# A change to a kernel

A Trainium2 kernel in Tile for eight cores. Each change is traced through the code before it is run; then its result is given, and at the end why.

## The inputs

From the reference program:

~~~python
kernel_name = 'mk_prb_d1_jaxref_r8_d7edf2'
_drawn_inputs = setup_float32
def setup_float32(seed: int=0):
    np.random.seed(seed)
    _w = jnp.asarray
    def _L0_attn_setup():
        import jax, jax.numpy as jnp
        import numpy as np
        B, S, E, H = (2, 256, 256, 16)
        D = E // H
        NEG = -1e+30
        def alibi_slopes(n_heads):
            return jnp.asarray(2.0 ** (-8.0 * np.arange(1, n_heads + 1) / n_heads), dtype=jnp.float32)
        key = jax.random.key(0)
        ks = jax.random.split(key, 5)
        sc = 0.02
        return {'x': jax.random.normal(ks[0], (B, S, E), dtype=jnp.float32), 'Wq': jax.random.normal(ks[1], (E, E), dtype=jnp.float32) * sc, 'Wk': jax.random.normal(ks[2], (E, E), dtype=jnp.float32) * sc, 'Wv': jax.random.normal(ks[3], (E, E), dtype=jnp.float32) * sc, 'Wo': jax.random.normal(ks[4], (E, E), dtype=jnp.float32) * sc, 'bo': jnp.zeros((E,), dtype=jnp.float32)}
    _L0_attn_in = _L0_attn_setup()
    def _L0_ffn_setup():
        import jax, jax.numpy as jnp
        import numpy as np
        TOP_K = 2
        key = jax.random.key(0)
        ks = jax.random.split(key, 4)
        G, S, F, E, H = (4, 256, 256, 8, 256)
        return {'x': jax.random.normal(ks[0], (G, S, F), dtype=jnp.float32), 'router_logits': jax.random.normal(ks[1], (F, E), dtype=jnp.float32) * 0.02, 'gating_einsum': jax.random.normal(ks[2], (E, 2, H, F), dtype=jnp.float32) * 0.02, 'linear': jax.random.normal(ks[3], (E, H, F), dtype=jnp.float32) * 0.02, 'per_expert_scale': jnp.ones((E,), dtype=jnp.float32), 'router_scale': jnp.ones((F,), dtype=jnp.float32)}
    _L0_ffn_in = _L0_ffn_setup()
    _d = {'L0_attn_x': _L0_attn_in['x'], 'L0_attn_Wq': _L0_attn_in['Wq'], 'L0_attn_Wk': _L0_attn_in['Wk'], 'L0_attn_Wv': _L0_attn_in['Wv'], 'L0_attn_Wo': _L0_attn_in['Wo'], 'L0_attn_bo': _L0_attn_in['bo'], 'L0_ffn_router_logits': _L0_ffn_in['router_logits'], 'L0_ffn_gating_einsum': _L0_ffn_in['gating_einsum'], 'L0_ffn_linear': _L0_ffn_in['linear'], 'L0_ffn_per_expert_scale': _L0_ffn_in['per_expert_scale'], 'L0_ffn_router_scale': _L0_ffn_in['router_scale']}
    _x0 = _d['L0_attn_x']
    _d['L0_attn_x'] = jax.random.normal(jax.random.fold_in(jax.random.key(0), 1), (4, 1024, 256), dtype=_x0.dtype)
    del _x0
    return _d
def setup_float32(seed=0):
    import zlib
    import numpy as np
    out = dict(_drawn_inputs(seed))
    spreads = {'L0_attn_bo': (0.0, 0.1),
     'L0_ffn_per_expert_scale': (1.0, 0.6),
     'L0_ffn_router_scale': (1.0, 0.6)}
    factors = {'L0_attn_Wq': 8.0,
     'L0_attn_Wk': 8.0,
     'L0_attn_Wv': 3.573,
     'L0_attn_Wo': 3.581,
     'L0_ffn_router_logits': 5.078,
     'L0_ffn_gating_einsum': 4.379,
     'L0_ffn_linear': 4.382}
    for name, (base, spread) in spreads.items():
        noise = np.random.default_rng([zlib.crc32(name.encode()), seed]).standard_normal(out[name].shape)
        drawn = base * np.exp(spread * noise) if base else spread * noise
        out[name] = jnp.asarray(drawn.astype(out[name].dtype))
    for name, factor in factors.items():
        out[name] = (out[name] * factor).astype(out[name].dtype)
    return out
def setup_inputs():
    return {k: jnp.asarray(v).astype(jnp.bfloat16) for k, v in setup_float32(0).items()}
~~~

## The kernel

This version passes the check below.

~~~python
import numpy as np
import ml_dtypes
import concourse.bass as bass
from concourse import mybir
BF = mybir.dt.bfloat16
F32 = mybir.dt.float32
ACT = mybir.ActivationFunctionType
OP = mybir.AluOpType
AX = mybir.AxisListType
PE = mybir.EngineType.PE
ACTE = mybir.EngineType.Activation
NH = 16
NSTEEP = 4
LAST = 3
TOK = np.concatenate([np.arange(0, 128, 2), np.arange(1, 128, 2)])
def input_shard_spec():
    return {"L0_attn_x": (("core_a", "core_b"), None, None)}
def _alibi_factors():
    a = 2.0 ** (-8.0 * np.arange(1, NH + 1) / NH) / 4.0
    tok = (np.arange(8)[None, :] * 128 + TOK[:, None]).astype(np.float64)
    f = np.zeros((128, 8, 28), np.float32)
    for h in range(NSTEEP):
        for v in range(4):
            f[:, :, h * 4 + v] = np.exp(np.minimum(a[h] * (tok - (256 * v + 128)), 60.0))
    for h in range(NSTEEP, NH):
        f[:, :, 12 + h] = np.exp(a[h] * (tok - 512))
    return f
def _masks():
    m = np.zeros((2, 128, 64), np.float32)
    for par in range(2):
        m[par] = TOK[:, None] <= 2 * np.arange(64)[None, :] + par
    return np.concatenate([m, m], axis=2).astype(ml_dtypes.bfloat16)
def _relative():
    tok = (np.arange(8)[:, None] * 128 + TOK[None, :]).reshape(-1)
    r = tok[None, None, :] - 768.0 - 2 * np.arange(128)[None, :, None] - np.arange(2)[:, None, None]
    return np.where(r <= 0, r, -1e30).astype(np.float32)
def _slot(h, j):
    return h * 4 + j if h < NSTEEP else 12 + h
def kernel(tc, ins, outs):
    nc = tc.nc
    out = outs[0]
    x = ins["L0_attn_x"]
    rm = np.stack([(np.arange(128) % 32) < 16, (np.arange(128) % 32) >= 16], axis=1).astype(np.float32)
    c32 = np.concatenate([_alibi_factors().reshape(128, 224), np.tile(np.arange(8.0), (128, 1)), rm], axis=1)
    c32_dram = nc.inline_tensor(np.ascontiguousarray(c32, dtype=np.float32), name="consts32")
    m_dram = nc.inline_tensor(_masks(), name="causal_m")
    c16 = np.eye(128).astype(ml_dtypes.bfloat16)
    i_dram = nc.inline_tensor(c16, name="ident_c")
    rel_dram = nc.inline_tensor(_relative(), name="alibi_rel")
    w_scr = nc.dram_tensor("w_scr", (8, 512), BF)
    with tc.sbuf_pool(name="sb", bufs=1) as sb, tc.sbuf_pool(name="work", bufs=2) as wk, \
            tc.psum_pool(name="psS", bufs=3) as psS, tc.psum_pool(name="psG", bufs=1) as psG, \
            tc.psum_pool(name="psC", bufs=1) as psC:
        DVE = mybir.EngineType.DVE
        manual = tc.manual_schedule()
        manual.__enter__()
        xn_ = sb.tile([128, 8, 256], BF, name="xnat")
        xv = x[0].rearrange("(c p two) e -> p c two e", p=128, two=2)
        def load_x(eng, c):
            eng.dma_start(out=xn_[:, 2 * c:2 * c + 2, :], in_=xv[:, c])
        load_x(nc.sync, 0)
        load_x(nc.scalar, 1)
        load_x(nc.scalar, 3)
        load_x(nc.sync, 2)
        eps_t = sb.tile([128, 2], F32, name="eps_t")
        zer = sb.tile([128, 512], BF, name="zer")
        nc.vector.memset(zer[:], 0.0)
        nc.vector.memset(eps_t[:, 0:1], 1e-5)
        nc.vector.memset(eps_t[:, 1:2], 256e-11)
        nc.scalar.preload_act_table_set("natural_log_exp_and_others")
        ones = sb.tile([128, 128], BF, name="ones")
        c16t = sb.tile([128, 128], BF, name="c16t")
        nc.sync.dma_start(out=c16t[:], in_=i_dram[:, :])
        ident = c16t[:, 0:128]
        wk_ = sb.tile([128, 2, 256], BF, name="wkk")
        wq_ = sb.tile([128, 2, 256], BF, name="wqq")
        wv_ = sb.tile([128, 2, 256], BF, name="wvv")
        wo_ = sb.tile([128, 2, 256], BF, name="woo")
        def load_w(t_, n):
            nc.sync.dma_start(out=t_[:], in_=ins[n].rearrange("(k p) d -> p k d", p=128))
        load_w(wk_, "L0_attn_Wk")
        load_w(wq_, "L0_attn_Wq")
        par = nc.partition_id(engines=[mybir.EngineType.SP, DVE]) % 2
        c32t = sb.tile([128, 234], F32, name="c32t")
        nc.sync.dma_start(out=c32t[:], in_=c32_dram[:, :])
        load_w(wv_, "L0_attn_Wv")
        ff = c32t[:, 0:224].rearrange("p (t s) -> p t s", t=8)
        iota8 = c32t[:, 224:232]
        rmask = c32t[:, 232:234]
        msk = sb.tile([128, 128], BF, name="msk")
        nc.sync.dma_start(out=msk[:], in_=m_dram[bass.ds(par, 1)].rearrange("o p j -> (o p) j"))
        wr = sb.tile([128, 2, 8], BF, name="wr")
        nc.gpsimd.dma_start(out=wr[:], in_=ins["L0_ffn_router_logits"].rearrange("(k p) e -> p k e", p=128))
        rs = sb.tile([128, 2, 1], BF, name="rs")
        nc.gpsimd.dma_start(out=rs[:], in_=ins["L0_ffn_router_scale"].rearrange("(k p o) -> p k o", p=128, o=1))
        pes = sb.tile([128, 8], BF, name="pes")
        nc.gpsimd.dma_start(out=pes[:], in_=ins["L0_ffn_per_expert_scale"][:].partition_broadcast(128))
        xrT = sb.tile([128, 2, 1024], BF, name="xrT")
        for h in range(2):
            nc.sync.dma_start_transpose(out=xrT[:, :, 512 * h:512 * h + 512], in_=x[0, 512 * h:512 * h + 512, :])
        wg = sb.tile([128, 8, 2, 512], BF, name="wg")
        ge = ins["L0_ffn_gating_einsum"]
        def load_gates(e):
            nc.sync.dma_start_transpose(out=wg[:, e], in_=ge[e].rearrange("two h f -> (two h) f"))
        for e in range(5):
            load_gates(e)
        pwarm = psS.tile([128, 1024], F32, name="pwarm", tag="S")
        for i in range(9):
            nc.tensor.matmul(pwarm[:, 0:512], zer[:, 0:128], zer[:], start=True, stop=True)
        PB = {0: [sb.tile([128, 1024], BF, name=f"P0_{i}") for i in range(4)],
              1: [sb.tile([128, 1024], BF, name=f"P1_{i}") for i in range(8)],
              2: [sb.tile([128, 1024], BF, name=f"P2_{i}") for i in range(6)]}
        Vf_ = sb.tile([128, 8, 520], BF, name="V")
        V = Vf_[:, :, 0:504].rearrange("p t (s d) -> p t s d", d=18)
        nc.gpsimd.memset(ones[:], 1.0)
        for b in PB[0]:
            nc.gpsimd.memset(b[:].rearrange("p (a c) -> p a c", c=256)[:, :, 0:64], 0.0)
        nc.gpsimd.memset(Vf_[:, 2:8, 0:288], 0.0)
        nc.gpsimd.memset(Vf_[:, :, 504:520], 0.0)
        st6 = sb.tile([128, 8, 6], F32, name="st6")
        mv = sb.tile([128, 8, 2], F32, name="mv")
        sd = sb.tile([128, 8], F32, name="sd")
        srt = sb.tile([128, 8], F32, name="srt")
        xnn = sb.tile([128, 8, 256], BF, name="xnn")
        xT = sb.tile([128, 2, 1024], BF, name="xT")
        xoT = sb.tile([128, 2, 512], BF, name="xoT")
        KT = sb.tile([128, 2, 1024], BF, name="KT")
        KR = sb.tile([128, 2, 1024], BF, name="KR")
        QT = sb.tile([128, 2, 2, 512], BF, name="QT")
        QR = sb.tile([128, 2, 2, 512], BF, name="QR")
        def stats(c):
            a, b = 2 * c, 2 * c + 1
            nc.vector.bn_stats(st6[:, a, :], xn_[:, a, :])
            nc.vector.bn_stats(st6[:, b, :], xn_[:, b, :])
            nc.vector.bn_aggr(mv[:, a, :], st6[:, a, :])
            nc.vector.bn_aggr(mv[:, b, :], st6[:, b, :])
        def rstd(c):
            cs = slice(2 * c, 2 * c + 2)
            nc.scalar.activation(sd[:, cs], mv[:, cs, 1], ACT.Ln, bias=eps_t[:, 0:1])
            nc.scalar.activation(sd[:, cs], sd[:, cs], ACT.Exp, scale=-0.5)
        def lnorm(c):
            for t in (2 * c, 2 * c + 1):
                nc.vector.tensor_scalar(xnn[:, t, :], xn_[:, t, :], mv[:, t, 0:1], sd[:, t:t + 1], OP.subtract, OP.mult)
        pts = {}
        def trans(c):
            if c % 2:
                pt = psS.tile([128, 2, 1024], BF, name="pt1", tag="S")[:, :, 0:256]
            else:
                pt = psG.tile([128, 2, 256], BF, name="pt", tag="g")[:]
            pts[c] = pt
            for t in range(2):
                for k in range(2):
                    nc.tensor.transpose(pt[:, k].rearrange("p (s t i) -> p t s i", t=2, i=64)[:, t], xnn[:, 2 * c + t, k * 128:k * 128 + 128], ident)
        def trans_out(c):
            nc.scalar.activation(xT[:, :, 256 * c:256 * c + 256], pts[c], ACT.Copy)
        def own(c):
            nc.vector.tensor_copy(
                xoT[:, :, 128 * c:128 * c + 128].rearrange("p k (t i) -> p k t i", i=64),
                xT[:, :, 256 * c:256 * c + 256].rearrange("p k (t i) -> p k t i", i=128)[:, :, :, bass.ds(par * 64, 64)])
        pks, pqs = {}, {}
        def heat(dst, n):
            for _ in range(n):
                nc.tensor.matmul(dst, zer[:, 0:128], zer[:], start=True, stop=True, skip_group_check=True)
        def k_mm(c, hot=0):
            if c < 2:
                pk = psS.tile([128, 1024], F32, name="pk", tag="S")[:, 0:512]
            else:
                pk = psG.tile([128, 512], F32, name="pk3", tag="g")[:]
            pks[c] = pk
            heat(pk, hot)
            for g in range(2):
                for k in range(2):
                    nc.tensor.matmul(pk[:, g * 256:(g + 1) * 256], wk_[:, k, g * 128:(g + 1) * 128], xT[:, k, 256 * c:256 * c + 256], start=(k == 0), stop=(k == 1), skip_group_check=True)
        def q_mm(c):
            cs = slice(128 * c, 128 * c + 128)
            w = 128 if c < 2 else 256
            if c < 3:
                pqs[c] = (psG if c == 2 else psC).tile([128, 2, w], F32, name="pq", tag="g" if c == 2 else "c")
            pq = pqs[min(c, 2)][:, :, 128 * (c // 3):128 * (c // 3) + 128]
            for g in range(2):
                for k in range(2):
                    nc.tensor.matmul(pq[:, g], wq_[:, k, g * 128:(g + 1) * 128], xoT[:, k, cs], start=(k == 0), stop=(k == 1), skip_group_check=True)
        def q_out(c):
            w = 128 if c < 2 else 256
            nc.vector.tensor_tensor(
                QT[:, :, :, 128 * c:128 * c + w], pqs[c][:].unsqueeze(2).broadcast_to((128, 2, 2, w)),
                rmask.unsqueeze(1).unsqueeze(3).broadcast_to((128, 2, 2, w)), OP.mult)
        def k_out(c):
            pk = pks[c].rearrange("p (g n) -> p g n", g=2)
            if c < 2:
                nc.scalar.activation(KT[:, :, 256 * c:256 * c + 256], pk, ACT.Copy)
            else:
                nc.vector.tensor_copy(KT[:, :, 256 * c:256 * c + 256], pk)
        def vals(c, hot=0):
            pv = (psG if c else psC).tile([128, 2, 256], F32, name="pv", tag="g" if c else "c")
            heat(pv[:].rearrange("p u n -> p (u n)"), hot)
            for u in range(2):
                t = 2 * c + u
                for k in range(2):
                    nc.tensor.matmul(pv[:, u, :], xT[:, k, t * 128:(t + 1) * 128], wv_[:, k], start=(k == 0), stop=(k == 1), skip_group_check=True)
            nc.vector.tensor_tensor(
                V[:, 2 * c:2 * c + 2, 16:28, 0:16], pv[:, :, 64:256].rearrange("p t (h d) -> p t h d", d=16),
                ff[:, 2 * c:2 * c + 2, 16:28].unsqueeze(3).broadcast_to((128, 2, 12, 16)), OP.mult)
            for u in range(2):
                t = 2 * c + u
                nc.vector.tensor_tensor(
                    V[:, t, 0:16, 0:16].rearrange("p (h v) d -> p h v d", v=4)[:, :, c:4],
                    pv[:, u, 0:64].rearrange("p (h d) -> p h d", d=16).unsqueeze(2).broadcast_to((128, 4, 4 - c, 16)),
                    ff[:, t, 0:16].rearrange("p (h v) -> p h v", v=4)[:, :, c:4].unsqueeze(3).broadcast_to((128, 4, 4 - c, 16)), OP.mult)
        wr2 = sb.tile([128, 2, 2, 8], BF, name="wr2")
        lg = sb.tile([128, 4, 8], F32, name="lg")
        mx = sb.tile([128, 4, 8], F32, name="mx")
        th = sb.tile([128, 4], F32, name="th")
        w_bf = sb.tile([128, 8, 4], BF, name="w_bf")
        rsf = sb.tile([128, 2], F32, name="rsf")
        wrf = sb.tile([128, 2, 8], F32, name="wrf")
        cm = sb.tile([128, 8], F32, name="cm")
        def split_weights():
            nc.gpsimd.tensor_copy(wr2[:, :, 0], wrf[:])
            nc.gpsimd.tensor_tensor(wr2[:, :, 1], wrf[:], wr2[:, :, 0], OP.subtract)
        def router_weights():
            pcs = psG.tile([128, 2, 8], F32, name="pcs", tag="g")
            for k in range(2):
                nc.tensor.matmul(pcs[:], ones[:], wr2[:, k], start=(k == 0), stop=(k == 1))
            nc.vector.tensor_reduce(cm[:], pcs[:].rearrange("p two e -> p e two"), AX.X, OP.add)
            nc.vector.scalar_tensor_tensor(wrf[:], cm[:].unsqueeze(1).broadcast_to((128, 2, 8)), -1.0 / 256, wrf[:], OP.mult, OP.add)
            split_weights()
        oh = sb.tile([128, 2, 4, 8], F32, name="oh")
        pr = sb.tile([128, 2, 4], F32, name="pr")
        def router():
            pl = psG.tile([128, 4, 2, 2, 8], F32, name="pl", tag="g")
            for t in range(8):
                for k in range(2):
                    nc.tensor.matmul(pl[:, t // 2, t % 2], xrT[:, k, 256 * (t // 2) + t % 2:256 * (t // 2) + 256:2], wr2[:, k], start=(k == 0), stop=(k == 1), skip_group_check=True)
            lga = sb.tile([128, 4, 16], F32, name="lga")
            nc.vector.tensor_reduce(lga[:].rearrange("p c (t e) -> p c t e", e=8), pl[:].rearrange("p c t two e -> p c t e two"), AX.X, OP.add)
            nc.vector.tensor_copy(lg[:], lga[:, :, bass.ds(par * 8, 8)])
        def router_top():
            ix = sb.tile([128, 4, 8], mybir.dt.uint32, name="ix")
            for t in range(4):
                nc.vector.max(mx[:, t], lg[:, t])
            for t in range(4):
                nc.vector.max_index(ix[:, t], mx[:, t], lg[:, t])
            nc.vector.tensor_tensor(th[:], mx[:, :, 0], mx[:, :, 1], OP.subtract)
            nc.vector.tensor_tensor(th[:], th[:], srt[:].rearrange("p (c two) -> p c two", two=2)[:, :, bass.ds(par, 1)].rearrange("p c o -> p (c o)"), OP.mult)
            ixf = sb.tile([128, 4, 2], F32, name="ixf")
            nc.vector.tensor_copy(ixf[:], ix[:, :, 0:2])
            for s in range(2):
                nc.vector.tensor_tensor(oh[:, s], ixf[:, :, s].unsqueeze(2).broadcast_to((128, 4, 8)), iota8.unsqueeze(1).broadcast_to((128, 4, 8)), OP.is_equal)
        def router_gates():
            nc.scalar.activation(pr[:, 1], th[:], ACT.Exp, scale=-1.0)
        def router_out():
            nc.vector.tensor_scalar(pr[:, 0], pr[:, 1], 1.0, None, OP.add)
            nc.vector.reciprocal(pr[:, 0], pr[:, 0])
            nc.vector.tensor_tensor(pr[:, 1], pr[:, 1], pr[:, 0], OP.mult)
            nc.vector.tensor_tensor(oh[:], oh[:], pr[:].unsqueeze(3).broadcast_to((128, 2, 4, 8)), OP.mult)
            nc.vector.tensor_tensor(oh[:, 0], oh[:, 0], oh[:, 1], OP.add)
            nc.vector.tensor_tensor(w_bf[:].rearrange("p e c -> p c e"), oh[:, 0], pes[:].unsqueeze(1).broadcast_to((128, 4, 8)), OP.mult)
        wb = sb.tile([128, 8, 512], BF, name="wb")
        def weights_out():
            pw = psG.tile([32, 128], BF, name="pw", tag="g")
            nc.tensor.transpose(pw[:], w_bf[:].rearrange("p e c -> p (e c)"), ident)
            wT = sb.tile([32, 128], BF, name="wT")
            nc.vector.tensor_copy(wT[:], pw[:])
            nc.sync.dma_start(out=w_scr[:, :].rearrange("e (c n) -> (e c) n", n=128), in_=wT[:])
        def wb_load():
            for q in range(2):
                nc.sync.dma_start(out=wb[:, 4 * q:4 * q + 4], in_=w_scr[4 * q:4 * q + 4, :].partition_broadcast(128))
        gg = sb.tile([128, 16, 512], BF, name="gg")
        hh = sb.tile([128, 16, 512], BF, name="hh")
        def gate_half(u, half, direct=False):
            e, m = u // 2, u % 2
            c0 = 256 * half + 128 * m
            pg = psG.tile([128, 512], F32, name="pg", tag="g")
            for k in range(2):
                nc.tensor.matmul(pg[:], wg[:, e, k, c0:c0 + 128], xoT[:, k], start=(k == 0), stop=(k == 1))
            if half:
                nc.vector.tensor_tensor(hh[:, u], pg[:], wb[:, e], OP.mult)
                if direct:
                    nc.vector.tensor_tensor(hh[:, u], hh[:, u], gg[:, u], OP.mult)
            elif direct:
                nc.scalar.activation(gg[:, u], pg[:], ACT.Gelu_apprx_tanh)
            else:
                nc.vector.tensor_copy(gg[:, u], pg[:])
        def gelu_batch(a, b, eng):
            nc.scalar.activation(gg[:, a:b], gg[:, a:b], ACT.Gelu_apprx_tanh)
            eng.tensor_tensor(hh[:, a:b], hh[:, a:b], gg[:, a:b], OP.mult)
        pca = sb.tile([128, 4, 16, 18], F32, name="pca")
        good = sb.tile([128, 4], F32, name="good")
        every = [sb.tile([128, 8, 256], BF, name=f"every{j}") for j in range(4)]
        fin = [sb.tile([128, 256], BF, name=f"fin{j}") for j in range(4)]
        outv = out.rearrange("b (j p two) f -> j p b (two f)", p=128, two=2)
        count = {0: 0, 1: 0, 2: 0}
        def s_pair(j, pair, hot=0):
            w = (256, 512, 768, 1024)[j]
            tiles_, streams = [], []
            for heads in pair:
                ps = psS.tile([128, 1024], F32, name="ps", tag="S")
                if not tiles_:
                    heat(ps[:, 0:512], hot)
                tiles_.append(ps)
                banks = ([], [])
                for i, h in enumerate(heads):
                    b = i * w
                    for t in [2 * j + 1, 2 * j] + list(range(2 * j)):
                        o, q0 = b + 256 + 128 * t, 128 * j
                        if t == 2 * j:
                            o = b + 128
                        elif t > 2 * j:
                            o, q0 = b + 64, 128 * j + 64
                        banks[o // 512].append((ps, h, t, o, q0))
                streams += banks
            for i in range(max(map(len, streams))):
                for q in streams:
                    for ps, h, t, o, q0 in q[i:i + 1]:
                        n = 128 * (j + 1) - q0
                        g, qd, hp = h // 8, (h % 8) // 2, h % 2
                        kk, qq = KT, QT
                        if j >= 2 and o >= 512:
                            kk, qq, qd = KR, QR, (qd + 2) % 4
                        r = slice(32 * qd, 32 * qd + 32)
                        nc.tensor.matmul(ps[:, o:o + n], kk[r, g, t * 128:(t + 1) * 128], qq[r, g, hp, q0:q0 + n], start=True, stop=True, skip_group_check=True)
            return tiles_
        def s_exp(j, heads, ps, eng):
            kind = min(j, 2)
            P = PB[kind][count[kind] % len(PB[kind])]
            count[kind] += 1
            w = (256, 512, 768, 1024)[j]
            nh = len(heads)
            Pv = P[:, 0:nh * w].rearrange("p (a b) -> p a b", b=w)
            Sv = ps[:, 0:nh * w].rearrange("p (a b) -> p a b", b=w)
            nc.scalar.activation(Pv[:, :, 64:w], Sv[:, :, 64:w], ACT.Exp, scale=0.25)
            eng.tensor_tensor(Pv[:, :, 64:192], Pv[:, :, 64:192], msk[:].unsqueeze(1).broadcast_to((128, nh, 128)), OP.mult)
            return P
        st = {}
        def start_acc(j):
            pc = psC.tile([128, 16, 32], F32, name="pc", tag="c")
            nc.tensor.matmul(pc[:].rearrange("p h d -> p (h d)"), zer[:, 0:128], zer[:], start=True, stop=False, skip_group_check=True)
            st[j] = pc
        def pv_tile(j, heads, P):
            if j not in st:
                start_acc(j)
            w = (256, 512, 768, 1024)[j]
            for i, h in enumerate(heads):
                for t in range(2 * j + 2):
                    o = i * w + (256 + 128 * t if t < 2 * j else 128 if t == 2 * j else 0)
                    nc.tensor.matmul(st[j][:, h, :], P[:, o:o + 128], Vf_[:, t, 18 * _slot(h, j):18 * _slot(h, j) + 32], start=False, stop=(t == 2 * j + 1), skip_group_check=True)
        def norm(j):
            pc = st[j]
            if j != LAST:
                nc.vector.tensor_copy(pca[:, j], pc[:, :, 0:18])
                src = pca[:, j]
            else:
                src = pc[:]
            rc = wk.tile([128, 16], F32, name="rc")
            nc.vector.reciprocal(rc[:], src[:, :, 16])
            cn = wk.tile([128, 16, 16], BF, name="cn", bufs=4)
            nc.vector.tensor_tensor(cn[:], src[:, :, 0:16], rc[:].unsqueeze(2).broadcast_to((128, 16, 16)), OP.mult)
            if j == LAST:
                nc.vector.tensor_copy(pca[:, j, :, 16:18], pc[:, :, 16:18])
            return cn
        def check(j):
            ok = wk.tile([128, 3, 16], F32, name="ok")
            nc.vector.tensor_scalar(ok[:, 0], pca[:, j, :, 16], 1e-25, None, OP.is_ge)
            nc.vector.tensor_scalar(ok[:, 1], pca[:, j, :, 16], 1e30, None, OP.is_le)
            nc.vector.scalar_tensor_tensor(ok[:, 2], pca[:, j, :, 16], 1e30, pca[:, j, :, 17], OP.mult, OP.is_ge)
            nc.vector.tensor_reduce(good[:, j:j + 1], ok[:], AX.XY, OP.min)
        pos = {}
        def down(j, q):
            if q == 0:
                pos[j] = psG.tile([128, 256], F32, name="po", tag="g")
            for u in range(4 * q, 4 * q + 4):
                nc.tensor.matmul(pos[j][:], hh[:, u, j * 128:(j + 1) * 128], lin[:, u // 2, u % 2], start=(u == 0), stop=False, skip_group_check=True)
        cTs = {}
        def ctx_t(*js):
            pt = psC.tile([128, len(js), 2, 128], BF, name="ptc", tag="c")
            for i, j in enumerate(js):
                for k in range(2):
                    nc.tensor.transpose(pt[:, i, k], norms[j][:, 8 * k:8 * k + 8].rearrange("p h d -> p (h d)"), ident)
            cT = wk.tile([128, len(js), 2, 128], BF, name="cT", tag=f"cT{len(js)}")
            nc.vector.tensor_copy(cT[:], pt[:])
            for i, j in enumerate(js):
                cTs[j] = cT[:, i]
        def finish(j, cc, again=False):
            po = pos[j]
            for k in range(2):
                nc.tensor.matmul(po[:], cTs[j][:, k], wo_[:, k], start=False, stop=(k == 1), skip_group_check=True)
            nc.vector.tensor_tensor(fin[j][:, 0:256], po[:], xb[:, j], OP.add)
            cc.remote_dma_broadcast_einops(every[j][:], fin[j][:], remote_sem=cc.sems[j], repeat="R p f -> S p R f")
        def store(j, cc):
            cc.wait_inc(cc.sems[j], 16, acquire=[every[j][:]])
            nc.sync.dma_start(out=outv[j], in_=every[j][:].rearrange("p (b two) f -> p b (two f)", two=2))
        flags = sb.tile([128, 8, 2], BF, name="flags")
        mine = sb.tile([128, 2], BF, name="mine")
        nc.vector.memset(mine[:], 1.0)
        pairs = [(0, [[8 * g + 4 * i + q for q in range(4)] for i in range(2)]) for g in range(2)]
        pairs += [(1, [[8 * g + hp + 4 * i, 8 * g + hp + 4 * i + 2] for i in range(2)]) for g in range(2) for hp in range(2)]
        for j in (2, 3):
            pairs += [(j, [[8 * g + 4 * i + hp], [8 * g + 4 * i + hp + 2]]) for g in range(2) for i in range(2) for hp in range(2)]
        lin = sb.tile([128, 8, 2, 256], BF, name="lin")
        xo = sb.tile([128, 4, 256], BF, name="xown")
        bo_b = sb.tile([128, 256], BF, name="bo_b")
        xb = sb.tile([128, 4, 256], F32, name="xb")
        xov = x[0].rearrange("(j p two) e -> two p j e", two=2, p=128)
        pend, norms = [], {}
        def pv_one(i):
            n, Ps = pend[0]
            j, pair = pairs[n]
            pv_tile(j, pair[i], Ps[i])
            if i == 1:
                pend.pop(0)
                if n + 1 == len(pairs) or pairs[n + 1][0] != j:
                    norms[j] = norm(j)
        after = {}
        def at(n, half, f, *a):
            after.setdefault((n, half), []).append(lambda: f(*a))
        def run(n, half):
            for f in after.get((n, half), []):
                f()
        def pair_s(n, hot=0):
            j, pair = pairs[n]
            eng = nc.vector if n == len(pairs) - 1 else nc.gpsimd
            pend.append((n, [s_exp(j, heads, ps, eng) for heads, ps in zip(pair, s_pair(j, pair, hot))]))
        def pair_step(n):
            pair_s(n)
            run(n, -1)
            ready = len(pend) > 1
            if ready:
                pv_one(0)
            run(n, 0)
            if ready:
                pv_one(1)
            run(n, 1)
        def late_loads():
            for e in range(5, 8):
                load_gates(e)
            nc.sync.dma_start(out=wo_[:], in_=ins["L0_attn_Wo"].rearrange("(k p) d -> p k d", p=128))
            nc.sync.dma_start(out=xo[:], in_=xov[bass.ds(par, 1)].rearrange("o p j e -> (o p) j e"))
            nc.sync.dma_start(out=bo_b[:], in_=ins["L0_attn_bo"][:].partition_broadcast(128))
        def roll_k():
            nc.sync.dma_start(out=KR[0:64], in_=KT[64:128])
            nc.sync.dma_start(out=KR[64:128], in_=KT[0:64])
        def roll_q():
            nc.sync.dma_start(out=QR[0:64, :, :, 256:512], in_=QT[64:128, :, :, 256:512])
            nc.sync.dma_start(out=QR[64:128, :, :, 256:512], in_=QT[0:64, :, :, 256:512])
        NA = 4
        def mid():
            def direct(i):
                u = NA + i
                big = psS.tile([128, 1024], F32, name="pgs", tag="S")
                pgs = [big[:, 0:512], big[:, 512:1024]]
                e, m = u // 2, u % 2
                for half in range(2):
                    c0 = 256 * half + 128 * m
                    for k in range(2):
                        nc.tensor.matmul(pgs[half], wg[:, e, k, c0:c0 + 128], xoT[:, k], start=(k == 0), stop=(k == 1))
                nc.scalar.activation(gg[:, u], pgs[0], ACT.Gelu_apprx_tanh)
                nc.vector.tensor_tensor(hh[:, u], pgs[1], wb[:, e], OP.mult)
                (nc.gpsimd if i in (2, 5, 7, 9) else nc.vector).tensor_tensor(hh[:, u], hh[:, u], gg[:, u], OP.mult)
            for i in range(12):
                direct(i)
                if i < 2:
                    pv_one(i)
                if i == 3:
                    ctx_t(0, 1, 2)
                if i in (1, 4):
                    gelu_batch(*((0, 2), (2, 4))[i // 4], nc.gpsimd)
        def prep():
            nc.gpsimd.tensor_copy(rsf[:], rs[:, :, 0])
            for k in range(2):
                nc.gpsimd.tensor_scalar(wrf[:, k], wr[:, k], rsf[:, k:k + 1], None, OP.mult)
            split_weights()
        def pv_pair():
            pv_one(0)
            pv_one(1)
        stats(0)
        rstd(0)
        stats(1)
        rstd(1)
        prep()
        nc.gpsimd.memset(V[:, :, :, 17], 1.0)
        for b in PB[1]:
            nc.gpsimd.memset(b[:].rearrange("p (a c) -> p a c", c=512)[:, :, 0:64], 0.0)
        for b in PB[2]:
            nc.gpsimd.memset(b[:, 0:64], 0.0)
        lnorm(0)
        trans(0)
        trans_out(0)
        lnorm(1)
        trans(1)
        trans_out(1)
        stats(2)
        own(0)
        k_mm(0)
        q_mm(0)
        own(1)
        k_out(0)
        q_out(0)
        rstd(2)
        lnorm(2)
        k_mm(1)
        q_mm(1)
        pair_s(0)
        q_out(1)
        k_out(1)
        stats(3)
        router_weights()
        rstd(3)
        trans(2)
        trans_out(2)
        lnorm(3)
        own(2)
        vals(0)
        nc.scalar.activation(srt[:], mv[:, :, 1], ACT.Ln, scale=256.0 * (1 + 1e-6), bias=eps_t[:, 1:2])
        nc.scalar.activation(srt[:], srt[:], ACT.Exp, scale=-0.5)
        nc.gpsimd.tensor_copy(V[:, :, :, 16], ff)
        pair_s(1)
        k_mm(2)
        trans(3)
        trans_out(3)
        k_out(2)
        pair_s(2)
        own(3)
        pv_pair()
        k_mm(3)
        k_out(3)
        roll_k()
        pair_s(3)
        q_mm(2)
        q_mm(3)
        q_out(2)
        roll_q()
        late_loads()
        pv_pair()
        vals(1)
        pair_s(4)
        router()
        router_top()
        pv_pair()
        pair_s(5)
        router_gates()
        vals(2)
        pv_pair()
        pair_s(6)
        router_out()
        pv_pair()
        gate_half(0, 0)
        pair_s(7)
        weights_out()
        wb_load()
        nc.sync.dma_start(out=lin[:], in_=ins["L0_ffn_linear"].rearrange("e (k p) f -> p e k f", p=128))
        pv_pair()
        vals(3)
        pv_pair()
        gate_half(1, 0)
        for u in range(2, 4):
            at(8 + u - 2, 0, gate_half, u, 0)
        for u in range(4):
            at(10 + u, 0, gate_half, u, 1)
        for j in range(4):
            at(10 + j, 1, lambda j=j: nc.gpsimd.tensor_tensor(xb[:, j], xo[:, j], bo_b[:], OP.add))
        for n in range(8, 14):
            pair_step(n)
        with tc.collective(replica_groups=[list(range(8))], shared_outs=[e_[:] for e_ in every] + [flags[:]], sems=5) as cc:
            for j in range(4):
                for q in range(4):
                    at(14 + 2 * j + q // 2, q % 2, down, j, q)
                if j < 3:
                    at(14 + 2 * j + 1, 1, finish, j, cc)
                    at(17 + j, 0, check, j)
            mid()
            for n in range(14, 22):
                pair_step(n)
            pv_one(0)
            pv_one(1)
            ctx_t(3)
            check(3)
            nc.vector.tensor_reduce(mine[:, 0:1], good[:], AX.X, OP.min)
            cc.remote_dma_broadcast_einops(flags[:], mine[:], remote_sem=cc.sems[4], repeat="R p f -> S p R f")
            finish(3, cc)
            for j in range(4):
                store(j, cc)
            cc.wait_inc(cc.sems[4], 16, acquire=[flags[:]])
        manual.__exit__(None, None, None)
        pf = psG.tile([1, 8], F32, name="pf", tag="g")
        nc.tensor.matmul(pf[:], ones[:, 0:1], flags[:, :, 0], start=True, stop=True)
        flag = sb.tile([1, 1], F32, name="flag")
        nc.vector.tensor_reduce(flag[:], pf[:], AX.X, OP.add)
        flagi = sb.tile([1, 1], mybir.dt.int32, name="flagi")
        nc.vector.tensor_copy(flagi[:], flag[:])
        fv = nc.values_load(flagi[0:1, 0:1], min_val=0, max_val=1024)
        with tc.If(fv < 1024):
            rel = sb.tile([128, 1024], F32, name="rel")
            nc.sync.dma_start(out=rel[:], in_=rel_dram[bass.ds(par, 1)].rearrange("o p j -> (o p) j"))
            Vf = sb.tile([128, 8, 16, 18], BF, name="Vf")
            nc.gpsimd.memset(Vf[:], 1.0)
            for t in range(8):
                pv = psG.tile([128, 256], F32, name="pvf", tag="g")
                for k in range(2):
                    nc.tensor.matmul(pv[:], xT[:, k, t * 128:(t + 1) * 128], wv_[:, k], start=(k == 0), stop=(k == 1))
                nc.vector.tensor_copy(Vf[:, t, :, 0:16], pv[:].rearrange("p (h d) -> p h d", d=16))
            with tc.collective(replica_groups=[list(range(8))], shared_outs=[e_[:] for e_ in every], sems=4) as cc:
                for j in range(4):
                    start_acc(j)
                    n = 256 * (j + 1)
                    for h in range(16):
                        g, hp = h // 8, h % 2
                        r = slice(16 * (h % 8 - hp), 16 * (h % 8 - hp) + 32)
                        ps = psS.tile([128, 1024], F32, name="psf", tag="S")
                        for c in range(0, n, 512):
                            m = min(512, n - c)
                            nc.tensor.matmul(ps[:, c:c + m], QT[r, g, hp, 128 * j:128 * j + 128], KT[r, g, c:c + m], start=True, stop=True)
                        sc = wk.tile([128, 1024], F32, name="sc", bufs=1)
                        nc.vector.scalar_tensor_tensor(sc[:, 0:n], rel[:, 768 - 256 * j:1024], float(2.0 ** (-(h + 1) / 2)), ps[:, 0:n], OP.mult, OP.add)
                        mxr = wk.tile([128, 2], F32, name="mxr")
                        nc.vector.tensor_reduce(mxr[:, 0:1], sc[:, 0:n], AX.X, OP.max)
                        nc.vector.tensor_scalar(mxr[:, 1:2], mxr[:, 0:1], -0.25, None, OP.mult)
                        Pq = wk.tile([128, 1024], BF, name="Pq", bufs=1)
                        nc.scalar.activation(Pq[:, 0:n], sc[:, 0:n], ACT.Exp, scale=0.25, bias=mxr[:, 1:2])
                        ptq = psG.tile([128, 1024], BF, name="ptq", tag="g")
                        for t in range(n // 128):
                            nc.tensor.transpose(ptq[:, t * 128:t * 128 + 128], Pq[:, t * 128:t * 128 + 128], ident)
                        Pk = wk.tile([128, 1024], BF, name="Pk", bufs=1)
                        nc.vector.tensor_copy(Pk[:, 0:n], ptq[:, 0:n])
                        for t in range(n // 128):
                            nc.tensor.matmul(st[j][:, h, 0:18], Pk[:, t * 128:t * 128 + 128], Vf[:, t, h, :], start=False, stop=(t == n // 128 - 1), skip_group_check=True)
                    norms[j] = norm(j)
                    for q in range(4):
                        down(j, q)
                    ctx_t(j)
                    finish(j, cc, again=True)
                for j in range(4):
                    store(j, cc)
~~~

## The check

Each version is built for the chip and then run in the instruction-level simulator with its race detector on. The run must end, and the outputs must be finite and agree with the reference within bounds. A version can fail by a data race, a semaphore race, a deadlock, NaN or inf, wrong values, a read of memory that it has not written, or a refusal by the build. The simulator fills memory that was never written with NaN and refuses most reads of bytes that still belong to an earlier tile. Tile gives a tile its slot at its first write; tiles of one tag take their slots in the order in which the code first writes them, while other ready work may be reordered; a deadlock over slots is found when the kernel is built.

## Change 1, to the kernel above

~~~diff
--- before.py
+++ after.py
@@ -175,7 +175,7 @@
             cs = slice(128 * c, 128 * c + 128)
             w = 128 if c < 2 else 256
             if c < 3:
-                pqs[c] = (psG if c == 2 else psC).tile([128, 2, w], F32, name="pq", tag="g" if c == 2 else "c")
+                pqs[c] = psC.tile([128, 2, w], F32, name="pq", tag="c")
             pq = pqs[min(c, 2)][:, :, 128 * (c // 3):128 * (c // 3) + 128]
             for g in range(2):
                 for k in range(2):
@@ -346,19 +346,14 @@
                     o = i * w + (256 + 128 * t if t < 2 * j else 128 if t == 2 * j else 0)
                     nc.tensor.matmul(st[j][:, h, :], P[:, o:o + 128], Vf_[:, t, 18 * _slot(h, j):18 * _slot(h, j) + 32], start=False, stop=(t == 2 * j + 1), skip_group_check=True)
         def norm(j):
-            pc = st[j]
-            if j != LAST:
-                nc.vector.tensor_copy(pca[:, j], pc[:, :, 0:18])
-                src = pca[:, j]
-            else:
-                src = pc[:]
+            src = pca[:, j] if j != LAST else st[j][:]
             rc = wk.tile([128, 16], F32, name="rc")
             nc.vector.reciprocal(rc[:], src[:, :, 16])
             cn = wk.tile([128, 16, 16], BF, name="cn", bufs=4)
             nc.vector.tensor_tensor(cn[:], src[:, :, 0:16], rc[:].unsqueeze(2).broadcast_to((128, 16, 16)), OP.mult)
             if j == LAST:
-                nc.vector.tensor_copy(pca[:, j, :, 16:18], pc[:, :, 16:18])
-            return cn
+                nc.vector.tensor_copy(pca[:, j, :, 16:18], st[j][:, :, 16:18])
+            norms[j] = cn
         def check(j):
             ok = wk.tile([128, 3, 16], F32, name="ok")
             nc.vector.tensor_scalar(ok[:, 0], pca[:, j, :, 16], 1e-25, None, OP.is_ge)
@@ -410,7 +405,10 @@
             if i == 1:
                 pend.pop(0)
                 if n + 1 == len(pairs) or pairs[n + 1][0] != j:
-                    norms[j] = norm(j)
+                    if j == LAST:
+                        norm(j)
+                    else:
+                        nc.vector.tensor_copy(pca[:, j], st[j][:, :, 0:18])
         after = {}
         def at(n, half, f, *a):
             after.setdefault((n, half), []).append(lambda: f(*a))
@@ -459,8 +457,12 @@
                 (nc.gpsimd if i in (2, 5, 7, 9) else nc.vector).tensor_tensor(hh[:, u], hh[:, u], gg[:, u], OP.mult)
             for i in range(12):
                 direct(i)
+                if i < 1:
+                    gate_half(3, 1)
                 if i < 2:
                     pv_one(i)
+                if i == 2:
+                    norm(2)
                 if i == 3:
                     ctx_t(0, 1, 2)
                 if i in (1, 4):
@@ -513,16 +515,15 @@
         vals(0)
         nc.scalar.activation(srt[:], mv[:, :, 1], ACT.Ln, scale=256.0 * (1 + 1e-6), bias=eps_t[:, 1:2])
         nc.scalar.activation(srt[:], srt[:], ACT.Exp, scale=-0.5)
+        pair_s(1)
         nc.gpsimd.tensor_copy(V[:, :, :, 16], ff)
-        pair_s(1)
         k_mm(2)
         trans(3)
         trans_out(3)
         k_out(2)
-        pair_s(2)
+        pair_s(2, 1)
         own(3)
-        pv_pair()
-        k_mm(3)
+        k_mm(3, 1)
         k_out(3)
         roll_k()
         pair_s(3)
@@ -531,35 +532,40 @@
         q_out(2)
         roll_q()
         late_loads()
-        pv_pair()
         vals(1)
         pair_s(4)
+        pv_pair()
+        pv_pair()
+        pair_s(5)
         router()
         router_top()
         pv_pair()
-        pair_s(5)
+        pair_s(6)
         router_gates()
         vals(2)
         pv_pair()
-        pair_s(6)
         router_out()
         pv_pair()
-        gate_half(0, 0)
         pair_s(7)
         weights_out()
         wb_load()
         nc.sync.dma_start(out=lin[:], in_=ins["L0_ffn_linear"].rearrange("e (k p) f -> p e k f", p=128))
+        gate_half(0, 0)
         pv_pair()
         vals(3)
+        pair_s(8)
         pv_pair()
         gate_half(1, 0)
+        pv_pair()
+        norm(0)
+        norm(1)
         for u in range(2, 4):
-            at(8 + u - 2, 0, gate_half, u, 0)
-        for u in range(4):
-            at(10 + u, 0, gate_half, u, 1)
+            at(9 + u - 2, 0, gate_half, u, 0)
+        for u in range(3):
+            at(11 + u, 0, gate_half, u, 1)
         for j in range(4):
             at(10 + j, 1, lambda j=j: nc.gpsimd.tensor_tensor(xb[:, j], xo[:, j], bo_b[:], OP.add))
-        for n in range(8, 14):
+        for n in range(9, 14):
             pair_step(n)
         with tc.collective(replica_groups=[list(range(8))], shared_outs=[e_[:] for e_ in every] + [flags[:]], sems=5) as cc:
             for j in range(4):
@@ -624,7 +630,9 @@
                         nc.vector.tensor_copy(Pk[:, 0:n], ptq[:, 0:n])
                         for t in range(n // 128):
                             nc.tensor.matmul(st[j][:, h, 0:18], Pk[:, t * 128:t * 128 + 128], Vf[:, t, h, :], start=False, stop=(t == n // 128 - 1), skip_group_check=True)
-                    norms[j] = norm(j)
+                    if j != LAST:
+                        nc.vector.tensor_copy(pca[:, j], st[j][:, :, 0:18])
+                    norm(j)
                     for q in range(4):
                         down(j, q)
                     ctx_t(j)
~~~

### Trace

1. The hunks in order.
 - `q_mm`: the `pq` tile of c = 2 moves from psG tag "g" to psC tag "c" (one slot).
 - `norm`: the copy into `pca` leaves it, and it now sets `norms[j]` itself.
 - `pv_one`: on the last pair of a j it copies `st[j]` to `pca[:, j]`, or calls `norm` for j = 3.
 - `mid`: adds `gate_half(3, 1)` at i = 0 and `norm(2)` at i = 2.
 - Straight-line part: the gpsimd copy of `ff` into `V[..., 16]` follows `pair_s(1)`; `pair_s(2, 1)` and `k_mm(3, 1)` gain a heat matmul; the `pv_pair` calls move later; `pair_s(8)` leaves the loop; `norm(0)` and `norm(1)` are added; the `at` indices shift.
 - Fallback: a copy to `pca`, then `norm(j)`.

2. Tag "c" has one slot, so can the new `pq` block it? Before the fallback, the writers in code order are pq0, pq1, `vals(0)`, pq2, pc0, pc1, pc2, ptc, pc3, ptc. `q_out(0)` precedes `q_mm(1)`. `q_out(1)` precedes `vals(0)`, whose vector reads precede `q_mm(2)`. `q_mm(3)` writes columns 128:256 of the same pq2, and `q_out(2)` reads it. The first `pv_pair`, which calls `start_acc(0)`, now stands after `pair_s(4)`, later than `q_out(2)`. In the old order pc0 was opened before `q_mm(2)`; that `pv_pair` was removed, and this is what frees the slot. Every release precedes the next first write in program order, so no slot cycle arises here.

3. pq2 is [128, 2, 256] fp32, 2 KiB, one bank. `q_mm(3)` uses `start` in that bank after the groups of `q_mm(2)` have ended. The Trainium skill's PSUM page says that `first_mm` clears bits and not data, so the finished columns survive. Each group is finished before the next one starts.

4. Do the pending pairs match their V data? Pairs 0-1 are j = 0, 2-5 are j = 1, 6-13 are j = 2, 14-21 are j = 3. After `pair_s(4)`, pend holds 0..4. Two `pv_pair` calls take 0 and 1. Pair 5 is added and 2 taken; 6 is added and 3 taken after `vals(2)`; 4 is taken after `router_out`; 7 is added, 5 taken, `vals(3)` run, 8 added, 6 taken, then 7 taken. Pend holds 8 alone.
 j = 0 needs t = 0, 1 (`vals(0)`); pair 2 needs t up to 3, and `vals(1)` precedes `pair_s(4)`; pair 6 needs t up to 5, and `vals(2)` is earlier. `V[..., 16]` is copied long before pair 0's products, and column 17 was set before that. No read meets unwritten bytes.

5. Can a later exp overwrite a P buffer that is still pending? PB[0] has 4 buffers for pairs 0 and 1, exactly 4. PB[1] has 8 for pairs 2-5, exactly 8. PB[2] has 6: pairs 6, 7, 8 fill it, and pair 9 returns to buffers 0 and 1. Pair 6 was consumed in code before pair 9, and Tile orders the overwrite behind those matmul reads. At trip n = 9 the step adds 9 and consumes 8; at n = 13 it adds 13 and consumes 12. Thus 13 remains for `mid`, as its two `pv_one` calls expect.

6. Is `pca` filled before `norm` reads it? j = 0 is copied at the end of pair 1, j = 1 at the end of pair 5; `norm(0)` and `norm(1)` stand after pair 7. `pair_s(8)` and the products of pair 6, which open pc2, come after pair 5's copy has released pc1. For j = 2 the copy is in `pv_one(1)` at i = 1, `norm(2)` at i = 2, `ctx_t(0, 1, 2)` at i = 3. For j = 3 `norm` runs inside `pv_one` from PSUM and copies columns 16:18 for `check(3)`; `ctx_t(3)` follows and reads `norms[3]`. `cn` has 4 buffers for four results, and `rc` has two with immediate use. The suspicion of a missing `norms[j]` closes.

7. In the fallback, `pca[:, j]` is copied from the fresh `st[j]` for j < 3 before `norm(j)`, and j = 3 reads `st[3]` directly. Without that copy `norm` would have taken the old sums; the line is there.

8. Gates: u = 2, 3 half 0 run at steps 9 and 10; u = 0, 1, 2 half 1 at 11, 12, 13; u = 3 half 1 in `mid` at i = 0. `gelu_batch(0, 2)` is at i = 1 and `gelu_batch(2, 4)` at i = 4, both later than their inputs. `wb` is loaded after `pair_s(7)`. `gate_half(0, 0)` and `(1, 0)` still precede. All keys 9..13 are visited, and the `xb` keys 10..13 too. The extra psG tile in `mid` is read at once, before `down` opens `pos[0]` at step 14.

9. The heat matmuls. `k_mm(3, 1)` writes zeros over pk3 in psG, then each group begins with `start=True` and rewrites all 512 columns; both use the full 128 rows. `pair_s(2, 1)` writes `ps[:, 0:512]` of the first tile from 128 rows of `zer`, then 32-row score matmuls write the same bank. Could these two TensorE writes collide? The tensor page of the skill says MATMULs start and complete in program order, while the PSUM page warns about different row tiles of one tiling mode in one bank. The heat occupies all four row groups and each later score matmul only 32 rows, so the two are not row tiles of one tiling mode. Its zeros are overwritten: j = 1, w = 512, with columns 64:512 of the first head written by t = 3, 2, 0, 1 at o = 64, 128, 256, 384. Columns 0:64 are not read by the exp. `zer` was set at the start. The mixed row sizes are the only residual doubt.

10. Does the moved gpsimd copy stall anything? It now follows the mask products of pair 1, whose inputs (exp, `msk`) do not depend on `V[..., 16]`. Tag "S" has three slots: a pair takes two, and the `pk`, `pt1` and gate tiles are read before the next pair needs theirs. `pt1` of `trans(3)` is read by `trans_out(3)` before `pair_s(2)`. With in-order engines and every wait pointing backwards in code order, no cycle appears.

11. Weighing: slots, P rotation, V order, the `pca` to `norm` chain and the gate order all close. The riskiest new access is the heat into the bank of pair 2's first score tile, closed by `start=True` on each score matmul with program order on one engine; next is pq2 in psC, closed by the first `pv_pair` standing after `q_out(2)`. The forecast is a pass.

Verdict before the run: it passes the check (chance of passing: 87 in 100).

### Result

The version passed the check.

## Why change 1 passed

A near version deadlocked:

~~~text
concourse.bass_interp.DeadlockException: Deadlock detected!
Tile ptc_1011 (needed by I-1012, InstMatmult from kernel.py::374) is waiting for a slot of tag 'c' of pool 'psC' (bufs=1); all of that tag's slots are held by pc_758.
If the tiles on a line above must be live at the same time, raise bufs= for their tag or give some of them another tag.
Core 0, ins I-1013, InstMatmult from kernel.py::374 deadlocked waiting for instruction I-1012, InstMatmult from kernel.py::374 to start in instruction I-1013
Core 0, ins I-1014, InstMatmult from kernel.py::374 deadlocked waiting for instruction I-1013, InstMatmult from kernel.py::374 to start in instruction I-1014
[cut]
~~~

From that version to this one:

~~~diff
--- before.py
+++ after.py
@@ -555,4 +555,5 @@
         vals(3)
         pair_s(8)
+        pv_pair()
         gate_half(1, 0)
         pv_pair()
~~~

The easiest place to break is the count of pending pairs when `mid` starts. After `pair_s(8)` the code now has `pv_pair()`, `gate_half(1, 0)`, `pv_pair()`. Eight `pv_pair` calls consume pairs 0 to 7, so `pend` holds 8 alone. Each step 9 to 13 adds one and consumes one, so 13 is left, and the two `pv_one` calls of `mid` (i = 0, 1) consume it. The second copies `st[2]` into `pca[:, 2]`, the last read of pc2. Only then come `norm(2)` at i = 2 and `ctx_t(0, 1, 2)` at i = 3, whose `ptc` takes the one slot of tag "c".

The near version lacks one `pv_pair()`. There `pend` enters `mid` as 12 and 13, `mid` consumes 12, and pair 13 waits for step 14. `ptc` then needs a slot that the still open accumulator holds, while the matmuls that would close it stand later on the same engine, in code order under `tc.manual_schedule()`. The message says so: `ptc_1011` waits for tag 'c' of `psC` (bufs=1), held by `pc_758` (by the code pc2, the one accumulator still open at that `ptc`). The slot rule, one slot for this tag with first writes in code order, comes from the check's text and the message; what closes the cycle is the code order on the engine under `tc.manual_schedule()`. The same miscount would also put `norm(2)` before the copy into `pca[:, 2]`; not run.

The trace in hindsight. Steps 4 to 6 decided it. Step 4 counts `pend` down to 8 alone, step 5 carries 13 into `mid`, and step 6 puts the pc2 copy at i = 1 before `ctx_t(0, 1, 2)` at i = 3. Recounted, these hold: eight calls take pairs 0 to 7, and steps 9 to 13 take 8 to 12. Step 2 lists the order pc2, ptc, pc3 on the single slot. The last step ranked the heat matmul and pq2 as riskiest, while the near version broke on the `pend` count. The pass settles in the simulator step 9's doubt about mixed row sizes; for a chip it stays open.

To carry over. When a change delays calls that drain a software pipeline, count the pending entries at each fixed drain point. Check that the last drain of an accumulator stands before the next tile of its one-slot tag is first written.
